# A change to a kernel

A Trainium2 kernel in raw Bass. Each change is traced through the code before it is run; then its result is given, and at the end why.

## The kernel

This version passes the check below. Parts that the changes do not touch are left out, as marked.

~~~python
from contextlib import ExitStack
import numpy as np
import concourse.bass as bass
from concourse import mybir
ALU = mybir.AluOpType
ACT = mybir.ActivationFunctionType
AX_X = mybir.AxisListType.X
F32 = mybir.dt.float32
F32R = mybir.dt.float32r
I32 = mybir.dt.int32
U8 = mybir.dt.uint8
P = 128
B, T, D = 8, 128, 512
KC = D // P
# ... lines 15 to 19 left out
HG = 2
NG = H2 // HG
HALF = B // 2
TILES = 2 * HG
E, RK, EA = 16, 8, 4
LN_EPS = 1e-5
PRIOR_EPS = 1e-12
SCALING = 2.0
# ... lines 28 to 33 stand in the diff
    def __init__(self, eng, sem, start):
        self.eng, self.sem, self.start, self.n = eng, sem, start, 0
    def link(self, ins):
        self.n += 1
        ins.then_inc(self.sem, 1)
        self.eng.wait_ge(self.sem, self.start + self.n)
def build(nc, a):
    out_d = a["out"].rearrange("b t d -> (b t) d")
    with ExitStack() as whole:
        def sb(ctx, name, shape, dt=F32):
            return ctx.enter_context(nc.sbuf_tensor(name, shape, dt))
        def sem(name):
            return whole.enter_context(nc.semaphore(name))
        banks = [whole.enter_context(nc.psum_tensor(f"bank{i}", [P, 512], F32)) for i in range(8)]
        xnT = [sb(whole, f"xnT_{s}", [P, KC, B * T], F32R) for s in ("hi", "lo")]
        acc = sb(whole, "acc", [P, B, D])
        stage = sb(whole, "stage", [P, KC * B * T])
# ... lines 51 to 58 stand in the diff
    if not isinstance(value, int) or value > 0:
        eng.wait_ge(sem, value)
def live(b):
    return not isinstance(b, int) or 0 <= b < B
def steps(eng, step):
    step(0, 0)
    step(1, 1)
    with eng.Fori(1, B // 2) as pair:
        step(2 * pair, 0)
        step(2 * pair + 1, 1)
    step(B, 0)
    step(B + 1, 1)
def self_attention(nc, a, whole, sb, sem, banks, xnT, acc, stage, ident, spare):
    with ExitStack() as ctx:
        NW = D + 2 * KV1 + D
        w_raw = [sb(ctx, f"w1_raw{i}", [P, NW]) for i in range(2)]
        w = [sb(ctx, f"w1_{s}", [P, KC, NW], F32R) for s in ("hi", "lo")]
        xT_raw = sb(ctx, "xT_raw", [P, KC, T])
        xT = [sb(ctx, f"xT_{s}", [P, KC, T], F32R) for s in ("hi", "lo")]
# ... lines 78 to 80 left out
        minus_half = sb(ctx, "minus_half", [P, 1])
        eps = sb(ctx, "eps", [P, 1])
# ... lines 83 to 96 left out
        onT = [sb(ctx, f"onT_{s}", [P, KC, T], F32R) for s in ("hi", "lo")]
# ... lines 98 to 100 left out
        st = sb(ctx, "st1", [P, 6])
        mv = sb(ctx, "mv1", [P, 2])
        cols = sb(ctx, "cols1", [P, 4])
        QB, KVB, TA, SA, SB_, PT, O0, O1 = banks
# ... lines 105 to 107 left out
        HB = H1 // 2
        s_const, s_w, s_x, s_res = sem("a_const_in"), [sem(f"a_weights_in{i}") for i in range(2)], sem("a_xT_in"), sem("a_x_in")
        s_stage, s_fill = sem("a_stage_in"), sem("a_filled")
        s_whi, s_wlo = sem("a_w_hi"), sem("a_w_lo")
# ... lines 112 to 120 left out
        s_y, s_bn, s_mv, s_r, s_x1, s_acc = (sem("a_" + n) for n in ("y", "bn", "mean_var", "inverse_roots", "x1", "acc"))
        s_xn, s_xnT, s_xnhi, s_xnlo = sem("a_xn"), sem("a_xn_transposed"), sem("a_xnT_hi"), sem("a_xnT_lo")
        c_pool = sem("a_pool_chain")
        block = ctx.enter_context(nc.Block())
# ... lines 125 to 128 left out
        def _(sp):
            for c in range(KC):
                if c >= 2:
                    sp.wait_ge(s_wlo, c - 1)
                sp.dma_start(w_raw[c % 2][:], a["w1"][c]).then_inc(s_w[c % 2], 16)
                if c == 0:
                    sp.dma_start(xT_raw[:], a["xT"][0]).then_inc(s_x, 16)
                if c == 1:
                    sp.dma_start(ident[:], a["ident"]).then_inc(s_const, 16)
                    sp.dma_start(rope[:], a["rope"]).then_inc(s_const, 16)
                    sp.dma_start(causal[:], a["causal"]).then_inc(s_const, 16)
                    sp.dma_start(lnw[:], a["lnw"].partition_broadcast(P)).then_inc(s_const, 16)
            with sp.Fori(1, B) as b:
                sp.wait_ge(s_xlo, b)
                sp.dma_start(xT_raw[:], a["xT"][bass.ds(b, 1)].rearrange("b p c t -> p (b c) t")).then_inc(s_x, 16)
# ... lines 144 to 327 left out
        def _(pe):
# ... lines 329 to 350 left out
            def step(t, par):
                for j in range(G1):
# ... lines 353 to 393 left out
                    if live(b):
# ... lines 395 to 398 left out
                        for r in range(R1):
                            h = R1 * i + r
                            col = (h % HB) * (DH1 + 1)
                            ins = nc.tensor.matmul(o_bank[h // HB][:, col:col + DH1 + 1], prT[:, i % 2, r],
                                                   v1[:, par if j < 2 else 1 - par, i, :],
                                                   start=True, stop=True)
                        ins.then_inc(s_pv, 1)
            steps(pe, step)
    return s_stage
def product(nc, out, parts, start=True):
    pairs = [p for part in parts for p in part]
# ... lines 410 to 416 stand in the diff
        mask = sb(ctx, "mask", [P, B, T])
        qk_raw = [sb(ctx, f"qk_raw{i}", [P, 2, KC, P]) for i in range(HG)]
        v_raw = sb(ctx, "v_raw", [P, KC, HG * DH2])
        o_raw = sb(ctx, "o_raw", [P, HG, D])
        wqk = [[sb(ctx, f"wqk{i}_{s}", [P, 2, KC, P], F32R) for s in ("hi", "lo")] for i in range(HG)]
        wv = [sb(ctx, f"wv_{s}", [P, KC, HG * DH2], F32R) for s in ("hi", "lo")]
        wo = [sb(ctx, f"wo_{s}", [P, HG, D], F32R) for s in ("hi", "lo")]
        bias = sb(ctx, "bias", [P, HG, T])
# ... lines 425 to 433 left out
        sums = sb(ctx, "sums", [P, 2, HALF])
        rsum = sb(ctx, "rsum", [P, 2, HALF])
        at = [sb(ctx, f"at_{s}", [P, 2, HG, HALF * T], F32R) for s in ("hi", "lo")]
# ... lines 437 to 442 stand in the diff
        s_qk_in = [sem(f"b_qk{i}_in") for i in range(HG)]
        s_v_in, s_o_in, s_bias_in = sem("b_v_in"), sem("b_o_in"), sem("b_bias_in")
        s_wqk_h = [sem(f"b_wqk{i}_hi") for i in range(HG)]
# ... lines 446 to 449 left out
        s_q, s_k, s_qT, s_kT = sem("b_q"), sem("b_k"), sem("b_qT"), sem("b_kT")
        s_v, s_vc = sem("b_v"), sem("b_v_copied")
        s_s, s_nm, s_e, s_p = sem("b_scores"), sem("b_negmax"), sem("b_exp"), sem("b_probs")
        s_t, s_prT, s_pv = sem("b_probs_transposed"), sem("b_prT"), sem("b_pv")
        s_ah, s_al = sem("b_at_hi"), sem("b_at_lo")
        s_out, s_acc = sem("b_out"), sem("b_acc")
        c_dve = sem("b_dve_chain")
        DVE_CHAIN = 3
        block = ctx.enter_context(nc.Block())
        def one(ap, g):
# ... lines 460 to 470 left out
        def _(sp):
            def load_qk(i, g):
                sp.dma_start(qk_raw[i][:], one(a["wqk"], g)[:, :, i].rearrange("g p q c j -> p (g q) c j"))\
                    .then_inc(s_qk_in[i], 16)
            def load_v(g):
                sp.dma_start(v_raw[:], one(a["wv"], g).rearrange("g p c j -> p (g c) j")).then_inc(s_v_in, 16)
            def load_o(g):
                sp.dma_start(o_raw[:], one(a["wo"], g).rearrange("g p i n -> p (g i) n")).then_inc(s_o_in, 16)
            def load_bias(g):
                sp.dma_start(bias[:], one(a["bias"], g).rearrange("g p i k -> p (g i) k")).then_inc(s_bias_in, 16)
            load_qk(0, 0)
            load_v(0)
            load_qk(1, 0)
# ... lines 484 to 489 stand in the diff
                n = a[name].shape[1]
                sp.dma_start(stage[:, at:at + n], a[name]).then_inc(s_experts_in, 16)
                at += n
            with sp.Fori(0, NG - 1) as g:
                sp.wait_ge(s_wv, g + 1)
                load_v(g + 1)
                sp.wait_ge(s_wqk[0], g + 1)
                load_qk(0, g + 1)
                sp.wait_ge(s_wqk[1], g + 1)
                load_qk(1, g + 1)
                sp.wait_ge(s_wo, g + 1)
# ... lines 501 to 506 stand in the diff
                n = TILES * g + s
                if s == 0:
                    pool.wait_ge(s_bias_in, 16 * g + 16)
                if not first or s >= 2:
                    pool.wait_ge(s_nm, n - 1)
# ... lines 512 to 523 stand in the diff
                act.wait_ge(s_qk_in[i], 16 * g + 16)
                if not first:
                    act.wait_ge(s_k, TILES * g - 1 + i)
                nc.scalar.copy(wqk[i][0][:], qk_raw[i][:]).then_inc(s_wqk_h[i], 1)
            def hi_v(g, first=False):
                act.wait_ge(s_v_in, 16 * g + 16)
                if not first:
                    act.wait_ge(s_v, B * g)
                nc.scalar.copy(wv[0][:], v_raw[:]).then_inc(s_wv_h, 1)
            def hi_o(g, first):
                act.wait_ge(s_o_in, 16 * g + 16)
                if not first:
                    act.wait_ge(s_out, B * g)
                nc.scalar.copy(wo[0][:], o_raw[:]).then_inc(s_wo_h, 1)
# ... lines 538 to 542 left out
            def copy_v(c, b, used):
# ... lines 544 to 546 left out
                nc.scalar.copy(v[:, b, :], PX[b % 2][:, 0:HG * DH2]).then_inc(s_vc, 1)
            def exps(n, s, first):
                act.wait_ge(s_nm, n + 1)
                if not first or s >= 2:
                    act.wait_ge(s_t, n - 1)
                for k in range(HALF):
                    e = nc.scalar.activation(pr[:, s % 2, k], sm[:, s % 2, k], ACT.Exp,
                                             bias=nmx[:, s % 2, k:k + 1], accum_out=sums[:, s % 2, k:k + 1])
                e.then_inc(s_e, 1)
            def copy_prT(n, first):
# ... lines 557 to 559 left out
                nc.scalar.copy(prT[:], PT[:].rearrange("p (b t) -> p b t", b=HALF)).then_inc(s_prT, 1)
            def at_hi(n, s, used):
                act.wait_ge(s_pv, n + 1)
# ... lines 563 to 568 stand in the diff
                    if s == 2:
                        if not last:
                            hi_v(g + 1)
                        hi_o(g, first)
                        if not last:
# ... lines 574 to 579 stand in the diff
                    prev = not (first and s == 0)
                    if prev:
                        copy_prT(n - 1, first and s == 1)
                    b = (HALF + 2 * s) % B
                    has_v = not (last and s >= 2)
                    used = (None if first else TILES * g) if s < 2 else TILES * g + 2
                    if has_v:
                        copy_v(2 * n + HALF, b, used)
                    if prev:
                        at_hi(n - 1, (s - 1) % TILES, old_out(g, s, first))
                    if has_v:
                        copy_v(2 * n + HALF + 1, b + 1, used)
                if last:
# ... lines 593 to 598 stand in the diff
                nc.scalar.copy(cT[0][:, c, :], stage[:, c * B * T:(c + 1) * B * T]).then_inc(s_chi, 1)
            hi_v(0, True)
            hi_qk(1, 0, True)
# ... lines 602 to 604 left out
            groups(act, step)
        @block.vector
        def _(dve):
            def lo(parts, raw, s_h, s_done, count):
                dve.wait_ge(s_h, count)
                nc.vector.tensor_tensor(parts[1][:], raw[:], f32(parts[0][:]), ALU.subtract).then_inc(s_done, 1)
            def masked_scores(n, s, first, link):
# ... lines 612 to 616 left out
                for k in range(HALF):
                    ins = nc.vector.tensor_tensor_reduce(sm[:, s % 2, k], S[s % 2][:, k * T:(k + 1) * T],
# ... lines 619 to 621 left out
                nc.vector.tensor_scalar(nmx[:, s % 2], mx[:, s % 2], -1.0, None, ALU.mult).then_inc(s_nm, 1)
            def normalise(n, s, link):
                dve.wait_ge(s_e, n + 1)
                link.link(nc.vector.tensor_scalar(rsum[:, s % 2], sums[:, s % 2], 0.5, None, ALU.max))
                link.link(nc.vector.reciprocal(rsum[:, s % 2], rsum[:, s % 2]))
                nc.vector.tensor_tensor(pr[:, s % 2], pr[:, s % 2],
                                        rsum[:, s % 2].rearrange("p (b one) -> p b one", one=1)
                                        .broadcast_to([P, HALF, T]), ALU.mult).then_inc(s_p, 1)
            def at_lo(n, s):
                dve.wait_ge(s_ah, n + 1)
                nc.vector.tensor_tensor(at[1][:, s // HG, s % HG], PO[:], f32(at[0][:, s // HG, s % HG]),
                                        ALU.subtract).then_inc(s_al, 1)
            def accumulate(n, j, b):
# ... lines 635 to 640 stand in the diff
                    link = Chain(dve, c_dve, DVE_CHAIN * n)
                    if s == 2 and not last:
# ... lines 643 to 649 stand in the diff
                        lo(wqk[1], qk_raw[1], s_wqk_h[1], s_wqk[1], g + 2)
                    normalise(n, s, link)
                    assert link.n == DVE_CHAIN
                    if not (first and s == 0):
                        at_lo(n - 1, (s - 1) % TILES)
                    if not (first and s < 2):
                        for j in range(2):
# ... lines 657 to 665 stand in the diff
            for c in range(KC):
                dve.wait_ge(s_chi, c + 1)
                nc.vector.tensor_tensor(cT[1][:, c, :], stage[:, c * B * T:(c + 1) * B * T], f32(cT[0][:, c, :]),
                                        ALU.subtract).then_inc(s_clo, 1)
            lo(wv, v_raw, s_wv_h, s_wv, 1)
            lo(wqk[1], qk_raw[1], s_wqk_h[1], s_wqk[1], 1)
            groups(dve, step)
        @block.tensor
        def _(pe):
            def project_qk(g, m, start=False):
                i, half = m % HG, m // HG
                tok = slice(half * HALF * T, (half + 1) * HALF * T)
# ... lines 678 to 688 left out
            def scores(n, s, first):
# ... lines 690 to 692 left out
                for k in range(HALF):
                    tok = slice(k * T, (k + 1) * T)
                    ins = nc.tensor.matmul(S[s % 2][:, tok], qT[:, s % 2, tok], kT[:, s % 2, tok],
                                           start=True, stop=True)
                ins.then_inc(s_s, 1)
            def transposes(n, s):
                pe.wait_ge(s_p, n + 1)
                for k in range(HALF):
                    ins = nc.tensor.transpose(PT[:, k * T:(k + 1) * T], pr[:, s % 2, k], ident[:])
                ins.then_inc(s_t, 1)
            def pv(n, s, v_ready, first):
                pe.wait_ge(s_prT, n + 1)
                pe.wait_ge(s_vc, v_ready)
                if not first:
                    pe.wait_ge(s_al, n)
                half, i = s // HG, s % HG
                for k in range(HALF):
                    ins = nc.tensor.matmul(PO[:, k * T:(k + 1) * T], v[:, half * HALF + k, i * DH2:(i + 1) * DH2],
                                           prT[:, k], start=True, stop=True)
                ins.then_inc(s_pv, 1)
            def output(b, half):
# ... lines 714 to 719 stand in the diff
                    prev, sp = not (first and s == 0), (s - 1) % TILES
                    has_v = not (last and s >= 2)
                    had_out = not (first and s < 3)
                    scores(n, s, first)
                    if not (last and s == TILES - 1):
                        project_qk(g if s < TILES - 1 else g + 1, (s + 1) % TILES)
                    if prev:
                        transposes(n - 1, sp)
                    for j in range(2):
                        if has_v:
                            b = (HALF + 2 * s + j) % B
                            pe.wait_ge(s_wv, g + 1 if s < 2 else g + 2)
                            if had_out:
                                pe.wait_ge(s_acc, 2 * n - 5 + j)
# ... lines 734 to 738 left out
                    if not (first and s < 2):
                        half = 0 if s >= 2 else 1
                        if s in (0, 2):
                            pe.wait_ge(s_al, n)
                        if s == 2:
                            pe.wait_ge(s_wo, g + 1)
                        for j in range(2):
                            if has_v:
                                pe.wait_ge(s_vc, 2 * n + HALF + 1 + j)
                            else:
                                pe.wait_ge(s_acc, 2 * n - 5 + j)
                            output((HALF + 2 * s + j) % B, half)
                if last:
# ... lines 752 to 761 stand in the diff
                if b >= 2:
# ... lines 763 to 950 stand in the diff
    wavelen = (f(2.0 * np.pi) / inv).astype(f)
    lo, hi = 1024 / 4.0, 1024 / 1.0
    inv2 = np.where(wavelen > hi, inv / f(32.0), inv).astype(f)
    smooth = ((f(1024) / wavelen - f(1.0)) / f(3.0)).astype(f)
    smoothed = ((f(1.0) - smooth) * inv2 / f(32.0) + smooth * inv2).astype(f)
    medium = ~(wavelen < hi) & ~(wavelen > lo)
# ... lines 957 to 963 left out
def kernel(x, ctx_4096, mask_BxSxS2_bk0, L0_attn_Wq, L0_attn_Wk, L0_attn_Wv, L0_attn_Wo, L0_xattn_position_bias,
# ... lines 965 to 1008 left out
    ins, aps = {}, {}
    for name, v in arrays.items():
        ins[f"in_{name}"] = np.ascontiguousarray(v)
        aps[name] = nc.dram_tensor(f"in_{name}", v.shape, mybir.dt.from_np(v.dtype), kind="ExternalInput").ap()
    aps["out"] = nc.dram_tensor("out_0", (B, T, D), F32, kind="ExternalOutput").ap()
# ... lines 1014 to 1016 left out
~~~

## The check

Each version is built for the chip and then run in the instruction-level simulator with its race detector on. The run must end, and the outputs must be finite and agree with the reference within bounds. A version can fail by a data race, a semaphore race, a deadlock, NaN or inf, wrong values, a read of memory that it has not written, or a refusal by the build. The simulator fills memory that was never written with NaN and refuses most reads of bytes that still belong to an earlier tile.

## Change 1, to the kernel above

~~~diff
--- before.py
+++ after.py
@@ -28,6 +28,8 @@
 MASKED = -1.0e30
 FLOOR = -1.0e29
 PARTS = ((0, 0), (0, 1), (1, 0))
+NE = E * RK + E
+EXPERT_INPUTS = ("wbase", "war", "wB", "b_base")
 def gate(nc, spare):
     nc.vector.memset(spare, 0.0)
 class Chain:
@@ -51,8 +53,7 @@
         ident = sb(whole, "ident", [P, P])
         spare = sb(whole, "spare", [P, 4])
         s_stage = self_attention(nc, a, whole, sb, sem, banks, xnT, acc, stage, ident, spare)
-        s_experts_in = cross_attention(nc, a, whole, sb, sem, banks, xnT, acc, stage, s_stage, ident, spare)
-        experts(nc, a, whole, sb, sem, banks, acc, stage, s_experts_in, ident, spare, out_d)
+        cross_attention(nc, a, whole, sb, sem, banks, xnT, acc, stage, s_stage, ident, spare, out_d)
 def f32(ap):
     return ap.bitcast(F32)
 def at_least(eng, sem, value):
@@ -410,7 +411,7 @@
     for i, (lhs, rhs) in enumerate(pairs):
         ins = nc.tensor.matmul(out, lhs, rhs, start=start and i == 0, stop=i == len(pairs) - 1)
     return ins
-def cross_attention(nc, a, whole, sb, sem, banks, xnT, acc, stage, s_stage, ident, spare):
+def cross_attention(nc, a, whole, sb, sem, banks, xnT, acc, stage, s_stage, ident, spare, out_d):
     with ExitStack() as ctx:
         cT = [sb(ctx, f"cT_{s}", [P, KC, B * T], F32R) for s in ("hi", "lo")]
         mask8 = sb(ctx, "mask8", [P, B, T], U8)
@@ -437,6 +438,49 @@
         S = banks[0:2]
         PQ, PK, PT, PO = banks[2:6]
         PX = banks[6:8]
+        small = {n: sb(ctx, f"{n}_in", [P, E]) for n in ("router_b", "prior", "iota")}
+        router_b, prior, iota = (small[n] for n in ("router_b", "prior", "iota"))
+        active = sb(ctx, "active", [P, EA], I32)
+        active_f = sb(ctx, "active_f", [P, EA])
+        hit = sb(ctx, "hit", [P, E])
+        prior_eps = sb(ctx, "prior_eps", [P, E])
+        count = sb(ctx, "count", [P, E])
+        logit0 = sb(ctx, "logit0", [P, E])
+        minus_half = sb(ctx, "minus_half2", [P, 2])
+        eps = sb(ctx, "eps2", [P, 2])
+        logit = sb(ctx, "logit", [P, 2, E])
+        nmax = sb(ctx, "nmax", [P, 2])
+        alpha = sb(ctx, "alpha", [P, 2, E])
+        asum = sb(ctx, "asum", [P, 2])
+        stx, mvx, rstx = sb(ctx, "st_x", [P, B, 6]), sb(ctx, "mv_x", [P, B, 2]), sb(ctx, "rstd_x", [P, B])
+        sty, mvy, rsty = sb(ctx, "st_y", [P, B, 6]), sb(ctx, "mv_y", [P, B, 2]), sb(ctx, "rstd_y", [P, B])
+        nmry = sb(ctx, "minus_mean_rstd", [P, B])
+        at0, views = 0, {}
+        for name in EXPERT_INPUTS:
+            n0 = a[name].shape[1]
+            views[name] = stage[:, at0:at0 + n0]
+            at0 += n0
+        wb_raw = views["wbase"].rearrange("p (c n) -> p c n", c=KC)
+        war_raw = views["war"].rearrange("p (c n) -> p c n", c=KC)
+        wB, b_base = views["wB"], views["b_base"]
+        wb = [cT[i][:, :, 0:D] for i in range(2)]
+        war = [cT[i][:, :, D:D + NE] for i in range(2)]
+        x2 = qk_raw[0][:].rearrange("p q c j -> p (q c j)").rearrange("p (i d) -> p i d", i=2)
+        upool = qk_raw[1][:].rearrange("p q c j -> p (q c j)")
+        u = upool[:, 0:2 * P].rearrange("p (i e r) -> p i e r", i=2, r=RK)
+        uT = upool[:, 2 * P:4 * P]
+        y2 = v_raw[:].rearrange("p c j -> p (c j)").rearrange("p (i d) -> p i d", i=2)
+        XT, AR, UT, BASE = [PQ, PK], S, PT, [PO, PX[0], PX[1]]
+        e_small, e_act_in, e_half = sem("c_small_in"), sem("c_active_in"), sem("c_minus_half")
+        e_pe, e_lp, c_pre = sem("c_prior_eps"), sem("c_log_prior"), sem("c_pre_chain")
+        e_wbh, e_wb, e_warh, e_war = sem("c_wb_hi"), sem("c_wb"), sem("c_war_hi"), sem("c_war")
+        e_bnx, e_mvx, e_vex, e_rx = sem("c_bn_x"), sem("c_mean_var_x"), sem("c_var_eps_x"), sem("c_rstd_x")
+        e_bny, e_mvy, e_vey, e_pwy, e_ry = (sem("c_" + n) for n in ("bn_y", "mean_var_y", "var_eps_y", "rstd_y", "shift_y"))
+        e_x2, e_xb, e_xt, e_xh, e_xl = (sem("c_" + n) for n in ("x2", "x2_bias", "x2_transposed", "x2T_hi", "x2T_lo"))
+        e_ar, e_lg, e_e, c_soft, e_u, e_ut, e_uc = (sem("c_" + n) for n in (
+            "experts_a", "logits", "alpha_exp", "soft_chain", "u", "u_transposed", "uT"))
+        e_base, e_y, e_o, e_st = sem("c_sum"), sem("c_y"), sem("c_o"), sem("c_stored")
+        SOFT = 6
         s_mask_in, s_experts_in = sem("b_mask_in"), sem("b_experts_in")
         s_chi, s_clo = sem("b_ctx_hi"), sem("b_ctx_lo")
         s_mask = sem("b_mask")
@@ -484,6 +528,9 @@
             sp.dma_start(mask8[:], a["mask"]).then_inc(s_mask_in, 16)
             load_bias(0)
             load_o(0)
+            for n0 in ("router_b", "prior", "iota"):
+                sp.dma_start(small[n0][:], a[n0]).then_inc(e_small, 16)
+            sp.dma_start(active[:], a["active"].partition_broadcast(P)).then_inc(e_act_in, 16)
             sp.wait_ge(s_clo, KC)
             at = 0
             for name in EXPERT_INPUTS:
@@ -501,6 +548,10 @@
                 load_o(g + 1)
                 sp.wait_ge(s_bm, TILES * g + TILES)
                 load_bias(g + 1)
+            for b in range(B):
+                sp.wait_ge(e_o, b + 1)
+                sp.dma_start(out_d[b * T:(b + 1) * T, :], acc[:, b]).then_inc(e_st, 16)
+            sp.wait_ge(e_st, 16 * B)
         @block.gpsimd
         def _(pool):
             def bias_mask(g, s, first):
@@ -512,12 +563,51 @@
                 nc.gpsimd.tensor_tensor(bm[:, s % 2], mask[:, HALF * (s // HG):HALF * (s // HG + 1), :],
                                         bias[:, s % HG:s % HG + 1, :].broadcast_to([P, HALF, T]), ALU.add)\
                     .then_inc(s_bm, 1)
+            def rstd_x(p):
+                pool.wait_ge(e_mvx, 2 * p + 2)
+                nc.gpsimd.tensor_tensor(rstx[:, 2 * p:2 * p + 2], mvx[:, 2 * p:2 * p + 2, 1], eps[:], ALU.add)\
+                    .then_inc(e_vex, 1)
+                pool.wait_ge(e_vex, p + 1)
+                nc.gpsimd.tensor_tensor(rstx[:, 2 * p:2 * p + 2], rstx[:, 2 * p:2 * p + 2], minus_half[:], ALU.pow)\
+                    .then_inc(e_rx, 1)
+            def add_bias(b):
+                pool.wait_ge(e_x2, b + 1)
+                nc.gpsimd.tensor_tensor(acc[:, b], x2[:, b % 2], b_base, ALU.add).then_inc(e_xb, 1)
+            def rstd_y(b):
+                pool.wait_ge(e_mvy, b + 1)
+                nc.gpsimd.tensor_tensor(rsty[:, b:b + 1], mvy[:, b, 1:2], eps[:, 0:1], ALU.add).then_inc(e_vey, 1)
+                pool.wait_ge(e_vey, b + 1)
+                nc.gpsimd.tensor_tensor(rsty[:, b:b + 1], rsty[:, b:b + 1], minus_half[:, 0:1], ALU.pow)\
+                    .then_inc(e_pwy, 1)
+                pool.wait_ge(e_pwy, b + 1)
+                nc.gpsimd.tensor_scalar(nmry[:, b:b + 1], mvy[:, b, 0:1], rsty[:, b:b + 1], -1.0, ALU.mult, ALU.mult)\
+                    .then_inc(e_ry, 1)
+            nc.gpsimd.memset(eps[:], LN_EPS)
+            nc.gpsimd.memset(minus_half[:], -0.5).then_inc(e_half, 1)
+            pool.wait_ge(e_half, 1)
             pool.wait_ge(s_mask, 1)
             for s in range(TILES):
                 bias_mask(0, s, True)
             with pool.Fori(1, NG) as g:
                 for s in range(TILES):
                     bias_mask(g, s, False)
+            pool.wait_ge(s_experts_in, 16 * len(EXPERT_INPUTS))
+            rstd_x(0)
+            add_bias(0)
+            add_bias(1)
+            rstd_x(1)
+            add_bias(2)
+            add_bias(3)
+            rstd_x(2)
+            add_bias(4)
+            add_bias(5)
+            rstd_x(3)
+            rstd_y(0)
+            rstd_y(1)
+            add_bias(6)
+            add_bias(7)
+            for b in range(2, B):
+                rstd_y(b)
         @block.scalar
         def _(act):
             def hi_qk(i, g, first=False):
@@ -563,6 +653,20 @@
                 if used is not None:
                     act.wait_ge(s_out, used)
                 nc.scalar.copy(at[0][:, s // HG, s % HG], PO[:]).then_inc(s_ah, 1)
+            def hi_x2(b):
+                act.wait_ge(e_xt, b + 1)
+                nc.scalar.copy(xnT[0][:, :, b * T:(b + 1) * T], XT[b % 2][:].rearrange("p (c t) -> p c t", c=KC))\
+                    .then_inc(e_xh, 1)
+            def exp_alpha(p):
+                act.wait_ge(e_lg, p + 1)
+                nc.scalar.activation(alpha[:], logit[:], ACT.Exp).then_inc(e_e, 1)
+            def copy_uT(p):
+                act.wait_ge(e_ut, p + 1)
+                nc.scalar.copy(uT, UT[:, 0:2 * T]).then_inc(e_uc, 1)
+            def last_norm(b):
+                act.wait_ge(e_ry, b + 1)
+                nc.scalar.activation(acc[:, b], y2[:, b % 2], ACT.Identity, bias=nmry[:, b:b + 1],
+                                     scale=rsty[:, b:b + 1]).then_inc(e_o, 1)
             def step(g, first, last):
                 for s in range(TILES):
                     n = TILES * g + s
@@ -574,6 +678,15 @@
                             hi_qk(0, g + 1)
                     if s == 3 and not last:
                         hi_qk(1, g + 1)
+                    if s == 1 and last:
+                        act.wait_ge(s_experts_in, 16 * len(EXPERT_INPUTS))
+                        act.wait_ge(s_k, TILES * NG - 2)
+                        for c in range(KC):
+                            nc.scalar.copy(wb[0][:, c], wb_raw[:, c]).then_inc(e_wbh, 1)
+                    if s == 3 and last:
+                        act.wait_ge(s_k, TILES * NG)
+                        act.wait_ge(s_v, B * NG)
+                        nc.scalar.copy(war[0], war_raw).then_inc(e_warh, 1)
                     exps(n, s, first)
                     if not (last and s == TILES - 1):
                         copy_qk(n + 1, s + 1)
@@ -593,6 +706,28 @@
                     n = TILES * NG
                     copy_prT(n - 1, False)
                     at_hi(n - 1, TILES - 1, B * (NG - 1))
+                    for b in range(4):
+                        hi_x2(b)
+                    exp_alpha(0)
+                    copy_uT(0)
+                    hi_x2(4)
+                    hi_x2(5)
+                    exp_alpha(1)
+                    copy_uT(1)
+                    hi_x2(6)
+                    hi_x2(7)
+                    last_norm(0)
+                    last_norm(1)
+                    exp_alpha(2)
+                    copy_uT(2)
+                    last_norm(2)
+                    last_norm(3)
+                    exp_alpha(3)
+                    copy_uT(3)
+                    for b in range(4, B):
+                        last_norm(b)
+            act.wait_ge(e_pe, 1)
+            nc.scalar.activation(logit0[:], prior_eps[:], ACT.Ln).then_inc(e_lp, 1)
             hi_qk(0, 0, True)
             act.wait_ge(s_stage, 16)
             for c in range(KC):
@@ -635,6 +770,58 @@
                 dve.wait_ge(s_out, 2 * n - HALF + j + 1)
                 dve.wait_ge(s_acc, 2 * n - HALF)
                 nc.vector.tensor_tensor(acc[:, b], acc[:, b], PX[b % 2][:], ALU.add).then_inc(s_acc, 1)
+            def stats_x(b):
+                dve.wait_ge(s_acc, B * (2 * NG - 1) + b + 1)
+                nc.vector.bn_stats(stx[:, b], acc[:, b]).then_inc(e_bnx, 1)
+                dve.wait_ge(e_bnx, b + 1)
+                gate(nc, spare[:, 2:3])
+                nc.vector.bn_aggr(mvx[:, b], stx[:, b]).then_inc(e_mvx, 1)
+            def norm_x(b):
+                dve.wait_ge(e_rx, b // 2 + 1)
+                if b >= 2:
+                    dve.wait_ge(e_xt, b - 1)
+                    dve.wait_ge(e_xb, b - 1)
+                nc.vector.tensor_scalar(x2[:, b % 2], acc[:, b], mvx[:, b, 0:1], rstx[:, b:b + 1], ALU.subtract,
+                                        ALU.mult).then_inc(e_x2, 1)
+            def lo_x2(b):
+                tok = slice(b * T, (b + 1) * T)
+                dve.wait_ge(e_xh, b + 1)
+                nc.vector.tensor_tensor(xnT[1][:, :, tok], XT[b % 2][:].rearrange("p (c t) -> p c t", c=KC),
+                                        f32(xnT[0][:, :, tok]), ALU.subtract).then_inc(e_xl, 1)
+            def wide(ap, n):
+                return ap.rearrange("p (one e) -> p one e", one=1).broadcast_to([P, 2, n])
+            def tall(ap):
+                return ap.rearrange("p (i one) -> p i one", one=1).broadcast_to([P, 2, E])
+            def soft(p):
+                link = Chain(dve, c_soft, SOFT * p)
+                ar = AR[p % 2][:, 0:2 * NE].rearrange("p (i n) -> p i n", i=2)
+                dve.wait_ge(e_ar, p + 1)
+                link.link(nc.vector.tensor_tensor(logit[:], ar[:, :, E * RK:NE], wide(logit0[:], E), ALU.add))
+                link.link(nc.vector.tensor_reduce(nmax[:], logit[:], AX_X, ALU.max))
+                nc.vector.tensor_tensor(logit[:], logit[:], tall(nmax[:]), ALU.subtract).then_inc(e_lg, 1)
+                dve.wait_ge(e_e, p + 1)
+                link.link(nc.vector.tensor_tensor(alpha[:], alpha[:], wide(count[:], E), ALU.mult))
+                link.link(nc.vector.reduce_sum(asum[:], alpha[:], AX_X))
+                link.link(nc.vector.reciprocal(asum[:], asum[:]))
+                link.link(nc.vector.scalar_tensor_tensor(out=alpha[:], in0=alpha[:], scalar=SCALING,
+                                                         in1=tall(asum[:]), op0=ALU.mult, op1=ALU.mult))
+                assert link.n == SOFT
+                if p >= 1:
+                    dve.wait_ge(e_ut, p)
+                nc.vector.tensor_tensor(u, ar[:, :, 0:E * RK].rearrange("p i (e r) -> p i e r", r=RK),
+                                        alpha[:].rearrange("p i (e one) -> p i e one", one=1)
+                                        .broadcast_to([P, 2, E, RK]), ALU.mult).then_inc(e_u, 1)
+            def sum_y(b):
+                dve.wait_ge(e_base, b + 1)
+                dve.wait_ge(e_xb, b + 1)
+                if b >= 2:
+                    dve.wait_ge(e_o, b - 1)
+                nc.vector.tensor_tensor(y2[:, b % 2], BASE[b % 3][:], acc[:, b], ALU.add).then_inc(e_y, 1)
+                dve.wait_ge(e_y, b + 1)
+                nc.vector.bn_stats(sty[:, b], y2[:, b % 2]).then_inc(e_bny, 1)
+                dve.wait_ge(e_bny, b + 1)
+                gate(nc, spare[:, 3:4])
+                nc.vector.bn_aggr(mvy[:, b], sty[:, b]).then_inc(e_mvy, 1)
             def step(g, first, last):
                 for s in range(TILES):
                     n = TILES * g + s
@@ -643,7 +830,17 @@
                         lo(wv, v_raw, s_wv_h, s_wv, g + 2)
                     if s == 2:
                         lo(wo, o_raw, s_wo_h, s_wo, g + 1)
+                    if s == 2 and last:
+                        for c in range(KC):
+                            dve.wait_ge(e_wbh, c + 1)
+                            nc.vector.tensor_tensor(wb[1][:, c], wb_raw[:, c], f32(wb[0][:, c]), ALU.subtract)\
+                                .then_inc(e_wb, 1)
                     masked_scores(n, s, first, link)
+                    if s == 3 and last:
+                        dve.wait_ge(e_warh, 1)
+                        nc.vector.tensor_tensor(war[1], war_raw, f32(war[0]), ALU.subtract).then_inc(e_war, 1)
+                        stats_x(0)
+                        stats_x(1)
                     if s == 2 and not last:
                         lo(wqk[0], qk_raw[0], s_wqk_h[0], s_wqk[0], g + 2)
                     if s == 3 and not last:
@@ -657,9 +854,57 @@
                             accumulate(n, j, (HALF + 2 * s + j) % B)
                 if last:
                     n = TILES * NG
+                    norm_x(0)
+                    norm_x(1)
                     at_lo(n - 1, TILES - 1)
-                    for j in range(HALF):
-                        accumulate(n, j, HALF + j)
+                    stats_x(2)
+                    stats_x(3)
+                    lo_x2(0)
+                    lo_x2(1)
+                    accumulate(n, 0, 4)
+                    norm_x(2)
+                    norm_x(3)
+                    accumulate(n, 1, 5)
+                    stats_x(4)
+                    stats_x(5)
+                    soft(0)
+                    accumulate(n, 2, 6)
+                    lo_x2(2)
+                    lo_x2(3)
+                    accumulate(n, 3, 7)
+                    norm_x(4)
+                    norm_x(5)
+                    stats_x(6)
+                    stats_x(7)
+                    soft(1)
+                    norm_x(6)
+                    norm_x(7)
+                    sum_y(0)
+                    sum_y(1)
+                    lo_x2(4)
+                    lo_x2(5)
+                    soft(2)
+                    sum_y(2)
+                    sum_y(3)
+                    lo_x2(6)
+                    lo_x2(7)
+                    sum_y(4)
+                    soft(3)
+                    for b in range(5, B):
+                        sum_y(b)
+            pre = Chain(dve, c_pre, 0)
+            dve.wait_ge(e_small, 48)
+            nc.vector.tensor_scalar(prior_eps[:], prior[:], PRIOR_EPS, None, ALU.add).then_inc(e_pe, 1)
+            dve.wait_ge(e_act_in, 16)
+            pre.link(nc.vector.tensor_copy(active_f[:], active[:]))
+            pre.link(nc.vector.tensor_scalar(count[:], iota[:], active_f[:, 0:1], None, ALU.is_equal))
+            for k in range(1, EA):
+                pre.link(nc.vector.tensor_scalar(hit[:], iota[:], active_f[:, k:k + 1], None, ALU.is_equal))
+                pre.link(nc.vector.tensor_tensor(count[:], count[:], hit[:], ALU.add))
+            dve.wait_ge(e_lp, 1)
+            pre.link(nc.vector.tensor_tensor(logit0[:], logit0[:], router_b[:], ALU.add))
+            pre.link(nc.vector.tensor_scalar(hit[:], count[:], 0.0, MASKED, ALU.is_equal, ALU.mult))
+            pre.link(nc.vector.tensor_tensor(logit0[:], logit0[:], hit[:], ALU.add))
             dve.wait_ge(s_mask_in, 16)
             nc.vector.tensor_scalar(mask[:], mask8[:], -1.0, -MASKED, ALU.add, ALU.mult).then_inc(s_mask, 1)
             lo(wqk[0], qk_raw[0], s_wqk_h[0], s_wqk[0], 1)
@@ -714,6 +959,54 @@
                 tok = slice((b - half * HALF) * T, (b - half * HALF + 1) * T)
                 product(nc, PX[b % 2][:], [[(at[p][:, half, i, tok], wo[q][:, i, :]) for i in range(HG)]
                                            for p, q in PARTS]).then_inc(s_out, 1)
+            def transpose_x2(b):
+                pe.wait_ge(e_x2, b + 1)
+                if b < 2:
+                    pe.wait_ge(s_qT if b == 0 else s_kT, TILES * NG)
+                else:
+                    pe.wait_ge(e_xl, b - 1)
+                for c in range(KC):
+                    ins = nc.tensor.transpose(XT[b % 2][:, c * T:(c + 1) * T], x2[:, b % 2, c * P:(c + 1) * P], ident[:])
+                ins.then_inc(e_xt, 1)
+            def x2_times(out, b, w, stop):
+                pairs = [(xnT[p][:, c, b * T:(b + 1) * T], w[q][:, c, :]) for p, q in PARTS for c in range(KC)]
+                for i, (lhs, rhs) in enumerate(pairs):
+                    ins = nc.tensor.matmul(out, lhs, rhs, start=i == 0, stop=stop and i == len(pairs) - 1)
+                return ins
+            def experts_a(p):
+                if p == 0:
+                    pe.wait_ge(e_war, 1)
+                if p < 2:
+                    pe.wait_ge(s_nm, TILES * NG - 1 + p)
+                else:
+                    pe.wait_ge(e_u, p - 1)
+                for i in range(2):
+                    pe.wait_ge(e_xl, 2 * p + i + 1)
+                    ins = x2_times(AR[p % 2][:, i * NE:(i + 1) * NE], 2 * p + i, war, True)
+                ins.then_inc(e_ar, 1)
+            def base(b):
+                if b == 0:
+                    pe.wait_ge(e_wb, KC)
+                    pe.wait_ge(s_al, TILES * NG)
+                elif b < 3:
+                    pe.wait_ge(s_acc, 2 * B * NG - 2 + b)
+                else:
+                    pe.wait_ge(e_y, b - 2)
+                pe.wait_ge(e_xl, b + 1)
+                x2_times(BASE[b % 3][:], b, wb, False)
+            def transpose_u(p):
+                pe.wait_ge(e_u, p + 1)
+                if p == 0:
+                    pe.wait_ge(s_prT, TILES * NG)
+                else:
+                    pe.wait_ge(e_uc, p)
+                for i in range(2):
+                    ins = nc.tensor.transpose(UT[:, i * T:(i + 1) * T], u[:, i].rearrange("p e r -> p (e r)"), ident[:])
+                ins.then_inc(e_ut, 1)
+            def experts_b(b):
+                pe.wait_ge(e_uc, b // 2 + 1)
+                nc.tensor.matmul(BASE[b % 3][:], uT[:, (b % 2) * T:(b % 2 + 1) * T], wB, start=False, stop=True)\
+                    .then_inc(e_base, 1)
             def step(g, first, last):
                 for s in range(TILES):
                     n = TILES * g + s
@@ -752,10 +1045,43 @@
                     n = TILES * NG
                     transposes(n - 1, TILES - 1)
                     pv(n - 1, TILES - 1, B * NG, False)
+                    transpose_x2(0)
+                    transpose_x2(1)
                     pe.wait_ge(s_al, n)
                     for j in range(HALF):
                         pe.wait_ge(s_acc, 2 * n - 5 + j)
                         output(HALF + j, 1)
+                        if j == 1:
+                            experts_a(0)
+                            transpose_x2(2)
+                            transpose_x2(3)
+                    experts_a(1)
+                    base(0)
+                    transpose_u(0)
+                    base(1)
+                    experts_b(0)
+                    experts_b(1)
+                    transpose_x2(4)
+                    transpose_x2(5)
+                    base(2)
+                    transpose_u(1)
+                    experts_b(2)
+                    experts_a(2)
+                    base(3)
+                    transpose_x2(6)
+                    transpose_x2(7)
+                    experts_b(3)
+                    base(4)
+                    transpose_u(2)
+                    experts_b(4)
+                    experts_a(3)
+                    base(5)
+                    experts_b(5)
+                    base(6)
+                    transpose_u(3)
+                    experts_b(6)
+                    base(7)
+                    experts_b(7)
             project_qk(0, 0, True)
             pe.wait_ge(s_wv, 1)
             for b in range(HALF):
@@ -763,188 +1089,6 @@
                     pe.wait_ge(s_vc, b - 1)
                 project_v(b)
             groups(pe, step)
-    return s_experts_in
-EXPERT_INPUTS = ("wbase", "war", "wB", "b_base", "router_b", "prior", "iota")
-def experts(nc, a, whole, sb, sem, banks, acc, stage, s_in, ident, spare, out_d):
-    at, views = 0, {}
-    for name in EXPERT_INPUTS:
-        n = a[name].shape[1]
-        views[name] = stage[:, at:at + n]
-        at += n
-    NE = E * RK + E
-    wb_raw = views["wbase"].rearrange("p (c n) -> p c n", c=KC)
-    war = views["war"].rearrange("p (c n) -> p c n", c=KC)
-    wB, b_base, router_b, prior, iota = (views[k] for k in EXPERT_INPUTS[2:])
-    with ExitStack() as ctx:
-        wb = [sb(ctx, f"wb_{s}", [P, KC, D], F32R) for s in ("hi", "lo")]
-        minus_half = sb(ctx, "minus_half2", [P, 1])
-        eps = sb(ctx, "eps2", [P, 1])
-        active = sb(ctx, "active", [P, EA], I32)
-        active_f = sb(ctx, "active_f", [P, EA])
-        hit = sb(ctx, "hit", [P, E])
-        prior_eps = sb(ctx, "prior_eps", [P, E])
-        count = sb(ctx, "count", [P, E])
-        logit0 = sb(ctx, "logit0", [P, E])
-        x2 = sb(ctx, "x2", [P, D])
-        x2T_f = sb(ctx, "x2T_f", [P, KC, T])
-        x2T = [sb(ctx, f"x2T_{s}", [P, KC, T], F32R) for s in ("hi", "lo")]
-        logit = sb(ctx, "logit", [P, E])
-        nmax = sb(ctx, "nmax", [P, 1])
-        alpha = sb(ctx, "alpha", [P, E])
-        asum = sb(ctx, "asum", [P, 1])
-        u = sb(ctx, "u", [P, E, RK])
-        uT = sb(ctx, "uT", [P, T])
-        y = sb(ctx, "y2", [P, 2, D])
-        st = [sb(ctx, f"st2_{k}", [P, 6]) for k in "xy"]
-        mv = [sb(ctx, f"mv2_{k}", [P, 2]) for k in "xy"]
-        rstd = [sb(ctx, f"rstd_{k}", [P, 1]) for k in "xy"]
-        XT, AR, UT = banks[0:3]
-        BASE = banks[3:5]
-        s_act_in = sem("c_active_in")
-        s_whi, s_wlo, s_pe, s_lp = sem("c_w_hi"), sem("c_w_lo"), sem("c_prior_eps"), sem("c_log_prior")
-        s_half = sem("c_minus_half")
-        s_bn, s_mv, s_ve, s_r = ([sem(f"c_{n}_{k}") for k in "xy"] for n in ("bn", "mean_var", "var_eps", "rstd"))
-        s_x2, s_xb, s_xt, s_xh, s_xl = (sem("c_" + n) for n in ("x2", "x2_bias", "x2_transposed", "x2T_hi", "x2T_lo"))
-        s_ar, s_lg, s_nm, s_e, s_u, s_ut, s_uc, s_mm = (sem("c_" + n) for n in (
-            "experts_a", "logits", "negmax", "alpha_exp", "u", "u_transposed", "uT", "sum"))
-        s_y, s_o, s_st = sem("c_y"), sem("c_o"), sem("c_stored")
-        c_dve, c_pre = sem("c_dve_chain"), sem("c_pre_chain")
-        N_IN = 16 * len(EXPERT_INPUTS)
-        SUMS = 4
-        block = ctx.enter_context(nc.Block())
-        @block.sync
-        def _(sp):
-            sp.dma_start(active[:], a["active"].partition_broadcast(P)).then_inc(s_act_in, 16)
-            with sp.Fori(0, B) as b:
-                sp.wait_ge(s_o, b + 1)
-                sp.dma_start(out_d[bass.ds(b * T, T), :], acc[:, bass.ds(b, 1), :].rearrange("p b d -> p (b d)"))\
-                    .then_inc(s_st, 16)
-            sp.wait_ge(s_st, 16 * B)
-        @block.gpsimd
-        def _(pool):
-            nc.gpsimd.memset(eps[:], LN_EPS)
-            nc.gpsimd.memset(minus_half[:], -0.5).then_inc(s_half, 1)
-            pool.wait_ge(s_half, 1)
-            pool.wait_ge(s_in, N_IN)
-            def step(t, par):
-                for k, b in ((1, t - 2), (0, t)):
-                    if live(b):
-                        pool.wait_ge(s_mv[k], b + 1)
-                        nc.gpsimd.tensor_tensor(rstd[k][:], mv[k][:, 1:2], eps[:], ALU.add)\
-                            .then_inc(s_ve[k], 1)
-                        pool.wait_ge(s_ve[k], b + 1)
-                        nc.gpsimd.tensor_tensor(rstd[k][:], rstd[k][:], minus_half[:], ALU.pow).then_inc(s_r[k], 1)
-                if live(t):
-                    pool.wait_ge(s_x2, t + 1)
-                    nc.gpsimd.tensor_tensor(acc[:, bass.ds(t, 1), :].rearrange("p b d -> p (b d)"), x2[:], b_base,
-                                            ALU.add).then_inc(s_xb, 1)
-            steps(pool, step)
-        @block.scalar
-        def _(act):
-            act.wait_ge(s_in, N_IN)
-            nc.scalar.copy(wb[0][:], wb_raw).then_inc(s_whi, 1)
-            act.wait_ge(s_pe, 1)
-            nc.scalar.activation(logit0[:], prior_eps[:], ACT.Ln).then_inc(s_lp, 1)
-            def step(t, par):
-                if live(t - 1):
-                    act.wait_ge(s_nm, t)
-                    nc.scalar.activation(alpha[:], logit[:], ACT.Exp, bias=nmax[:]).then_inc(s_e, 1)
-                if live(t):
-                    act.wait_ge(s_xt, t + 1)
-                    nc.scalar.copy(x2T[0][:], XT[:].rearrange("p (c t) -> p c t", c=KC))
-                    nc.scalar.copy(x2T_f[:], XT[:].rearrange("p (c t) -> p c t", c=KC)).then_inc(s_xh, 1)
-                if live(t - 1):
-                    act.wait_ge(s_ut, t)
-                    nc.scalar.copy(uT[:], UT[:, 0:T]).then_inc(s_uc, 1)
-            steps(act, step)
-        @block.vector
-        def _(dve):
-            pre = Chain(dve, c_pre, 0)
-            dve.wait_ge(s_act_in, 16)
-            dve.wait_ge(s_in, N_IN)
-            nc.vector.tensor_scalar(prior_eps[:], prior, PRIOR_EPS, None, ALU.add).then_inc(s_pe, 1)
-            pre.link(nc.vector.tensor_copy(active_f[:], active[:]))
-            pre.link(nc.vector.tensor_scalar(count[:], iota, active_f[:, 0:1], None, ALU.is_equal))
-            for k in range(1, EA):
-                pre.link(nc.vector.tensor_scalar(hit[:], iota, active_f[:, k:k + 1], None, ALU.is_equal))
-                pre.link(nc.vector.tensor_tensor(count[:], count[:], hit[:], ALU.add))
-            dve.wait_ge(s_lp, 1)
-            pre.link(nc.vector.tensor_tensor(logit0[:], logit0[:], router_b, ALU.add))
-            pre.link(nc.vector.tensor_scalar(hit[:], count[:], 0.0, MASKED, ALU.is_equal, ALU.mult))
-            pre.link(nc.vector.tensor_tensor(logit0[:], logit0[:], hit[:], ALU.add))
-            dve.wait_ge(s_whi, 1)
-            nc.vector.tensor_tensor(wb[1][:], wb_raw, f32(wb[0][:]), ALU.subtract).then_inc(s_wlo, 1)
-            def stats(k, src, b):
-                nc.vector.bn_stats(st[k][:], src).then_inc(s_bn[k], 1)
-                dve.wait_ge(s_bn[k], b + 1)
-                gate(nc, spare[:, 2 + k:3 + k])
-                nc.vector.bn_aggr(mv[k][:], st[k][:]).then_inc(s_mv[k], 1)
-            def norm(k, dst, src, b):
-                dve.wait_ge(s_r[k], b + 1)
-                return nc.vector.tensor_scalar(dst, src, mv[k][:, 0:1], rstd[k][:], ALU.subtract, ALU.mult)
-            def row(b):
-                return acc[:, bass.ds(b, 1), :].rearrange("p b d -> p (b d)")
-            def step(t, par):
-                if live(t - 2):
-                    dve.wait_ge(s_mm, t - 1)
-                    nc.vector.tensor_tensor(y[:, par], BASE[par][:], row(t - 2), ALU.add).then_inc(s_y, 1)
-                if live(t):
-                    stats(0, row(t), t)
-                if live(t - 2):
-                    dve.wait_ge(s_y, t - 1)
-                    stats(1, y[:, par], t - 2)
-                if live(t - 1):
-                    dve.wait_ge(s_ar, t)
-                    nc.vector.tensor_tensor(logit[:], AR[:, E * RK:NE], logit0[:], ALU.add).then_inc(s_lg, 1)
-                    dve.wait_ge(s_lg, t)
-                    nc.vector.tensor_reduce(nmax[:], logit[:], AX_X, ALU.max, negate=True).then_inc(s_nm, 1)
-                if live(t):
-                    at_least(dve, s_xb, t)
-                    norm(0, x2[:], row(t), t).then_inc(s_x2, 1)
-                if live(t - 1):
-                    link = Chain(dve, c_dve, SUMS * (t - 1))
-                    dve.wait_ge(s_e, t)
-                    link.link(nc.vector.tensor_tensor(alpha[:], alpha[:], count[:], ALU.mult))
-                    link.link(nc.vector.reduce_sum(asum[:], alpha[:], AX_X))
-                    link.link(nc.vector.reciprocal(asum[:], asum[:]))
-                    link.link(nc.vector.tensor_scalar(alpha[:], alpha[:], asum[:], SCALING, ALU.mult, ALU.mult))
-                    assert link.n == SUMS
-                    nc.vector.tensor_tensor(u[:], AR[:, 0:E * RK].rearrange("p (e r) -> p e r", r=RK),
-                                            alpha[:].rearrange("p (e one) -> p e one", one=1)
-                                            .broadcast_to([P, E, RK]), ALU.mult).then_inc(s_u, 1)
-                if live(t):
-                    dve.wait_ge(s_xh, t + 1)
-                    nc.vector.tensor_tensor(x2T[1][:], XT[:].rearrange("p (c t) -> p c t", c=KC), f32(x2T[0][:]),
-                                            ALU.subtract).then_inc(s_xl, 1)
-                if live(t - 2):
-                    norm(1, row(t - 2), y[:, par], t - 2).then_inc(s_o, 1)
-            steps(dve, step)
-        @block.tensor
-        def _(pe):
-            pe.wait_ge(s_in, N_IN)
-            pe.wait_ge(s_wlo, 1)
-            def step(t, par):
-                if live(t - 1):
-                    pe.wait_ge(s_xl, t)
-                    at_least(pe, s_u, t - 1)
-                    for c in range(KC):
-                        ins = nc.tensor.matmul(AR[:, 0:NE], x2T_f[:, c, :], war[:, c, :],
-                                               start=c == 0, stop=c == KC - 1)
-                    ins.then_inc(s_ar, 1)
-                    pairs = [(x2T[p][:, c, :], wb[q][:, c, :]) for p, q in PARTS for c in range(KC)]
-                    for i, (lhs, rhs) in enumerate(pairs):
-                        nc.tensor.matmul(BASE[1 - par][:], lhs, rhs, start=i == 0, stop=False)
-                if live(t):
-                    pe.wait_ge(s_x2, t + 1)
-                    for c in range(KC):
-                        ins = nc.tensor.transpose(XT[:, c * T:(c + 1) * T], x2[:, c * P:(c + 1) * P], ident[:])
-                    ins.then_inc(s_xt, 1)
-                if live(t - 1):
-                    pe.wait_ge(s_u, t)
-                    nc.tensor.transpose(UT[:, 0:T], u[:].rearrange("p e r -> p (e r)"), ident[:]).then_inc(s_ut, 1)
-                    pe.wait_ge(s_uc, t)
-                    nc.tensor.matmul(BASE[1 - par][:], uT[:], wB, start=False, stop=True).then_inc(s_mm, 1)
-            steps(pe, step)
 def rope_tables():
     f = np.float32
     inv = (1.0 / np.power(f(500000.0), np.arange(0, DH1, 2, dtype=f) / f(DH1))).astype(f)
~~~

### Trace

1. The diff, hunk by hunk.
- `NE` becomes a module constant and `EXPERT_INPUTS`, now four names, moves to the top; `experts` is no longer called and its work moves into `cross_attention`, which now takes `out_d`.
- New small tiles (`small`, `active`, `logit`, `alpha`, `stx`...), views on `stage`, `cT`, `qk_raw[0]`, `qk_raw[1]`, `v_raw`; bank aliases XT=[PQ,PK], AR=S, UT=PT, BASE=[PO,PX0,PX1]; `e_*` semaphores.
- sync: four small loads, then output stores after the groups.
- gpsimd: `rstd_x`, `add_bias`, `rstd_y` after the bias masks.
- scalar: `hi_x2`, `exp_alpha`, `copy_uT`, `last_norm`; weight splits at last s=1 and s=3; a tail; a Ln prologue.
- vector: `stats_x`, `norm_x`, `lo_x2`, `soft`, `sum_y`; splits at last s=2 and s=3; a reordered tail; a prologue.
- tensor: `transpose_x2`, `experts_a`, `base`, `transpose_u`, `experts_b`; a tail.
- The old `experts` with its own Block is removed.

2. Shapes of the views. `stage` has 4*8*128 = 4096 columns. wbase 4*512 = 2048, war 4*144 = 576, wB 512 and b_base 512 make 3648, which fits. `qk_raw[i]` has 2*4*128 = 1024 columns: x2 takes 2*512, u takes 0:256 (2*16*8), uT takes 256:512. `wb` is `cT` columns 0:512, `war` is 512:656. AR holds 2*144 = 288 fp32, within one bank of 512. `uT` and `wB` are both F32. The added small tiles come to roughly 2 KiB per partition at most, so no sum is formed.

3. Prologue: can it stall? DVE waits `e_small` 48 and `e_act_in` 16; sync issues those DMAs before `sp.wait_ge(s_clo, KC)` and with no wait printed ahead of them. DVE increments `e_pe` first, ACT waits `e_pe` 1 and increments `e_lp`, DVE then waits `e_lp` 1. There is no cycle. The count/hit sequence goes through `pre.link`, one wait per operation, so same-engine read-after-write is covered.

4. ACT at last s=1 overwrites `cT[0]` columns 0:512, the tokens of batches 0 to 3. Does PE still read them? The wait is `s_k >= TILES*NG-2`, that is, K tiles m=0 and m=1 (half 0) of the last group. V for batches 0 to 3 of that group was projected at s=2,3 of the previous group, earlier in PE order than m=1 of the last group, and the Trainium skill's TensorE page says matmuls complete in program order. Batches 4 to 7 are at columns 512 and up. The increment of `s_k` stands in lines left out; its use in `hi_qk` agrees with one count per tile. PE issues `project_qk(g, 1)` at s=0, so the wait can be met. No overlap there.

5. DVE at last s=2 writes `cT[1]` columns 0:512 behind `e_wbh >= c+1`, which follows the same `s_k` wait. At s=3 ACT waits `s_k >= TILES*NG` and `s_v >= B*NG`. The last K tile is issued by PE at s=2, and V at s=0,1, so war's columns are free and the wait is reachable.

6. Next in DVE order at last s=3: `stats_x(0)`, before `normalise` and before that step's accumulates. Its first line is `dve.wait_ge(s_acc, B * (2 * NG - 1) + b + 1)`. What does `s_acc` hold there?
The only printed increment is in `accumulate`, one per call. Calls: first group, s=2 and s=3, two each = 4; each later group 4*2 = 8; the tail `for j in range(HALF)` formerly 4. Total 4 + 8*(NG-1) + 4 = 8*NG = B*NG.
`accumulate` itself waits `s_acc >= 2*n - HALF`: for n = 2 this is 0, for n = 4 it is 4, for a tail n = 4*NG it is 8*NG-4, exactly the number of earlier calls. `act.wait_ge(s_out, B * g)` also takes B outputs a group.

7. Values at last s=3, n = 4*NG-1: `s_acc` is 2*n-4 = 8*NG-6. `stats_x(0)` asks for 8*(2*NG-1)+1 = 16*NG-7. With NG=2 that is 25 against 10, with a total ever reachable of 16. With NG=4 it is 57 against 26, with a total of 32. The value of H2 is left out, but 16*NG-7 > 8*NG-6 for every NG >= 1. Batch 0's last accumulate, at last s=2, brings the count to 8*NG-7 = B*(NG-1)+1, so the constant in the wait is off by B*NG.

8. Could another instruction raise `s_acc`? `s_acc` is `sem("b_acc")`, distinct from the "a_acc" of self-attention. The other DVE helpers in the printed text increment other names. An extra increment would also make the exact waits `2*n - HALF` and PE's `2 * n - 5 + j` pass early. The semaphore starts at zero: the first group's waits are 0 for DVE and -1 for PE under `Chain`-independent counting, and the later ones grow from there. Nothing lifts it by B*NG.

9. Who follows? DVE is one in-order queue, so everything behind the wait, including the remaining accumulates, is never issued. Pool's `rstd_x(0)` waits `e_mvx` 2 and gets 0. ACT finishes its last `exps` once `s_nm` is there, then waits for `s_p`-dependent transposes in `copy_prT`. PE waits `s_p`. Sync waits `e_o` 1. All engines stop.

10. Remaining places, briefly. `base(b)` for b=1,2 waits `s_acc >= 2*B*NG-2+b`, that is 16*NG-1 and 16*NG, against a total of 8*NG: the same doubled factor and a second stall. `x2` over `qk_raw[0]`: the last reader is DVE's `lo(wqk[0], ...)` at g=NG-2, ordered after ACT's copy by `s_wqk_h` and covered by DVE's own later `c_dve` waits before `x2` is written, so the alias closes. `add_bias(b)` overwrites `acc[:, b]` only after `e_x2`, and `sum_y` waits `e_xb`. The ring `BASE[b % 3]` for b>=3 waits `e_y >= b-2`, the read of batch b-3.

11. Weighing: the wait in `stats_x(0)` cannot be met on any schedule, and it is met before any of the overlaid buffers x2, u or y2 is written. The earlier new accesses (`wb`, `war` into `cT`) close on `s_k` and `s_v`. The forecast is a deadlock in the last group, with DVE waiting on `s_acc`; `base(1)` would be the next stall.

Verdict before the run: it deadlocks (chance of passing: 4 in 100).

### Result

The version deadlocked.

~~~text
DeadlockException: Deadlock detected!
simulate(): machine quiescent with 35 timeline(s) still parked — deadlock:
  core 0 I-2146: parked on SemWait { wait: SyncWait { sync_type: semaphore, id: 181, ant_name: Some("c_o"), wait_mode: sem_ge_imm, wait_value: Some(1), wait_reg: None }, receive_overhead_ns: 0 }
  core 0 I-2205: parked on SemWait { wait: SyncWait { sync_type: semaphore, id: 159, ant_name: Some("c_mean_var_x"), wait_mode: sem_ge_imm, wait_value: Some(2), wait_reg: None }, receive_overhead_ns: 35 }
  core 0 I-2648: parked on SemWait { wait: SyncWait { sync_type: semaphore, id: 212, ant_name: Some("b_probs_transposed"), wait_mode: sem_ge_imm, wait_value: Some(64), wait_reg: None }, receive_overhead_ns: 4 }
[cut]
~~~

## Trying a fix

Steps 6 and 7 found it: the doubled `NG` in `stats_x` blocks DVE, leaving Pool at `c_mean_var_x` 2, sync at `c_o` 1, ACT at `b_probs_transposed` 64; the message is cut. Step 10's `base` wait repeats the slip. Both need counts from B outputs per group.

~~~diff
--- before.py
+++ after.py
@@ -772,5 +772,5 @@
                 nc.vector.tensor_tensor(acc[:, b], acc[:, b], PX[b % 2][:], ALU.add).then_inc(s_acc, 1)
             def stats_x(b):
-                dve.wait_ge(s_acc, B * (2 * NG - 1) + b + 1)
+                dve.wait_ge(s_acc, B * (NG - 1) + b + 1)
                 nc.vector.bn_stats(stx[:, b], acc[:, b]).then_inc(e_bnx, 1)
                 dve.wait_ge(e_bnx, b + 1)
@@ -990,5 +990,5 @@
                     pe.wait_ge(s_al, TILES * NG)
                 elif b < 3:
-                    pe.wait_ge(s_acc, 2 * B * NG - 2 + b)
+                    pe.wait_ge(s_acc, B * NG - 2 + b)
                 else:
                     pe.wait_ge(e_y, b - 2)
~~~

The waits now name batch b's last accumulate and the last reads of PX[0] and PX[1], at counts B*NG-1 and B*NG. Every such accumulate precedes `stats_x(b)` in DVE order. Walking the tail across the engines finds no cycle, and the ring and overlay waits close. The remaining risk is a hidden race or wrong value in the newly reached tail, or a left-out count such as `s_qT`; success is clearly more likely. Chance of passing: 88 in 100.

The patched version passed the check.

The passing run confirms that both corrected waits can be met and that the rest of the reordered tail ends in the simulator with agreeing outputs; the patched version was not run on a chip. The patch cures the fault and gives up none of the moved work. The `base` hunk was not tested alone. The success forecast rested in part on left-out counts such as `s_qT`, as it says.

## Why change 1 failed

By the code's arithmetic, an in-order queue stops for good at a wait whose value its semaphore never reaches, and `s_acc` ends at B\*NG. Before the change, expert work stood in its own Block and waited only on its own semaphores and on `s_in`, so no wait there needed a running `s_acc` count. A chip would hang too, since nothing raises the semaphore further; not run.

The trace in hindsight. The forecast of the trace was right and by the real cause. Steps 6 and 7 decided it, and they hold.

Step 8 is false in "-1 for PE": `had_out = not (first and s < 3)` makes the first such PE wait n=3, j=0, which is 1. The verdict does not rest on it.

Step 9's parks for Pool, ACT and sync match the message. Step 10's second fault was real by the arithmetic; the patched version has it corrected. Step 4 rested on left-out lines for the `s_k` increment. The passing run, whose repair leaves those lines alone, supports the buffer overlays in steps 4, 5 and 10 in the simulator.

To carry over. When work is moved behind waits on an existing cumulative semaphore, count every increment over first, middle and last group and tail, and compare each new wait value with the final total and, where the waiting engine alone raises the semaphore, with the count then held.
